# A change to a kernel

A Trainium2 kernel in raw Bass. Each change is traced through the code before it is run; then its result is given, and at the end why.

## The inputs

From the reference program:

~~~python
kernel_name = 'mk_cond_seq_d2_seqx_r4_2eda0f'
~~~

The reference program's inputs, by name, type and shape:

~~~text
x: float32 [128, 64, 256]
itok_B_0_2: int32 [128]
itok_B_0_15: int32 [128]
L0_cond_w1_nr: float32 [256, 256]
L0_cond_b1_nr: float32 [256]
L0_cond_w2_nr: float32 [256, 256]
L0_cond_b2_nr: float32 [256]
L0_cond_w1_tsr: float32 [256, 256]
L0_cond_b1_tsr: float32 [256]
L0_cond_w2_tsr: float32 [256, 256]
L0_cond_b2_tsr: float32 [256]
L0_cond_w1_sr: float32 [256, 512]
L0_cond_b1_sr: float32 [512]
L0_cond_w2_sr: float32 [512, 256]
L0_cond_b2_sr: float32 [256]
L0_cond_w3_sr: float32 [256, 256]
L0_cond_b3_sr: float32 [256]
L0_cond_gamma: float32 [256]
L0_cond_beta: float32 [256]
L1_cond_down_W: float32 [64, 256]
L1_cond_down_b: float32 [64]
L1_cond_up_W: float32 [256, 64]
L1_cond_up_b: float32 [256]
L1_cond_expert_W: float32 [16, 64, 64]
L1_cond_expert_b: float32 [16, 64]
L1_cond_domain_emb: float32 [16, 64]
L1_cond_ln_gamma: float32 [256]
L1_cond_ln_beta: float32 [256]
~~~

## The kernel

This version passes the check below. Parts that the changes do not touch are left out, as marked.

~~~python
from contextlib import ExitStack
import concourse.bass as bass
from concourse import mybir
F32 = mybir.dt.float32
F32R = mybir.dt.float32r
I32 = mybir.dt.int32
ALU = mybir.AluOpType
ACT = mybir.ActivationFunctionType
AX = mybir.AxisListType
P = 128
EPS = 1e-5
# ... lines 12 to 23 stand in the diff
    TT = N // P
    S_MIN = B // G
    S_MAX = S_MIN + KINDS - 1
    POS = (S_MAX + 1) * G
    WIDTH = POS + 6 * G
    assert B == P and 2 * T == P and 2 * A == P and TT == 2 and KC == 2
    assert out.shape[0] == B + KINDS * (G - 1)
    with ExitStack() as ctx:
        def sb(name, shape, dt=F32):
            return ctx.enter_context(nc.sbuf_tensor(name, shape, dt))
        def ps(name, shape):
# ... lines 35 to 71 stand in the diff
        ones2 = sb("ones2", [2, P], F32R)
        seq_no = sb("seq_no", [P, 1])
        pos_no = sb("pos_no", [P, POS])
        sc = sb("sort_scratch", [P, 40])
        kind1 = sb("kind_onehot", [P, KINDS])
        start = sb("kind_start", [P, KINDS + 1])
        nslot_i = sb("kind_slots_i", [P, KINDS], I32)
        nslot_s = sb("kind_slots_s", [P, KINDS], I32)
        table_at = sb("table_at", [P, 1])
        kind_no = sb("kind_no", [P, 1])
        place = sb("place", [P, POS])
        below = sb("below", [P, POS])
        pad = sb("pad_scratch", [1, 4, POS])
        IDS = sb("ids", [1, 4, WIDTH], I32)
        BND = sb("bounds", [1, KINDS], I32)
        BE = sb("expert_const", [A + 1, TE])
        CH = sb("const_hi", [TE, H], F32R)
        CL = sb("const_lo", [TE, H], F32R)
        T1 = sb("table_hi", [P, TE * H], F32R)
        T2 = sb("table_lo", [A + 2, TE * H], F32R)
        mhalf = sb("minus_half", [P, TT])
        XF = [sb(f"x{p}", [P, G, T, KC]) for p in range(2)]
        XH = [sb(f"x_hi{p}", [P, G, T, KC], F32R) for p in range(2)]
        XL = [sb(f"x_lo{p}", [P, G, T, KC], F32R) for p in range(2)]
        h1 = sb("h1", [P, 2 * KC, N])
        h1h = sb("h1_hi", [P, 2 * KC, N], F32R)
        h1l = sb("h1_lo", [P, 2 * KC, N], F32R)
        h2 = sb("h2", [P, KC, N])
        h2h = sb("h2_hi", [P, KC, N], F32R)
        h2l = sb("h2_lo", [P, KC, N], F32R)
        ZN = sb("zn", [P, TT, H])
        YT = [sb(f"yt{p}", [P, KC, N]) for p in range(2)]
        GF = [sb(f"gelu_f{p}", [P, N]) for p in range(2)]
        S = [sb(f"stack{p}", [P, TT, 3, T], F32R) for p in range(2)]
        X2 = [sb(f"stack_hi{p}", [A + 2, TT, 3, T], F32R) for p in range(2)]
        N2 = [sb(f"n{p}", [P, TT, H]) for p in range(2)]
        O = [sb(f"o{p}", [P, TT, H]) for p in range(2)]
        ST = [[sb(f"st{n}{p}", [P, TT, 6]) for p in range(2)] for n in range(2)]
        MV = [[sb(f"mv{n}{p}", [P, TT, 2]) for p in range(2)] for n in range(2)]
        VE = [[sb(f"ve{n}{p}", [P, TT]) for p in range(2)] for n in range(2)]
        RS = [[sb(f"rs{n}{p}", [P, TT]) for p in range(2)] for n in range(2)]
        NM = [[sb(f"nm{n}{p}", [P, TT]) for p in range(2)] for n in range(2)]
        H0 = ps("ps_h0", [P, 2, N])
        H1 = ps("ps_h1", [P, 2, N])
        ZP = [ps(f"ps_z{p}", [P, TT, H]) for p in range(2)]
        TP = ps("ps_t", [P, KC, N])
# ... lines 118 to 130 stand in the diff
        s_zero_last = sem("s_zero_last")
        s_placed = sem("s_placed")
        s_weights = sem("s_weights")
        s_rank = sem("s_rank")
# ... lines 135 to 137 left out
        s_const_ps = sem("s_const_ps")
        s_ct = sem("s_ct")
        s_ct_in = sem("s_ct_in")
        s_lb = sem("s_lb")
        s_lb_low = sem("s_lb_low")
        s_fold = sem("s_fold")
        s_fold_hi = sem("s_fold_hi")
        s_fold_lo = sem("s_fold_lo")
        s_stack = sem("s_stack")
# ... lines 147 to 175 left out
        s_made = sem("s_made")
        u_ps = sem("u_ps")
        n2_act = sem("n2_act")
        o_mul = sem("o_mul")
# ... lines 180 to 194 stand in the diff
                    yield g - lag
            elif where == MAIN or g >= lag:
                yield g - lag
        def bounds(eng):
            eng.wait_ge(s_load_ids, 1)
            _, v = nc.values_load_multi_w_load_instructions(
                BND[0:1, 0:KINDS], engines=[eng.engine], min_val=0, max_val=S_MAX,
                skip_runtime_bounds_check_because="sums of counts that add up to the number of sequences")
            return v
        def four(eng, row, slot, top):
            _, v = nc.values_load_multi_w_load_instructions(
                IDS[0:1, row, bass.ds(slot * G, G)], engines=[eng.engine], min_val=0, max_val=top,
                skip_runtime_bounds_check_because="the entries are worked out from one-hot sums")
            return v
        def kind_of(eng, slot):
            _, v = nc.values_load_multi_w_load_instructions(
                IDS[0:1, 3, bass.ds(slot * G, 1)], engines=[eng.engine], min_val=0, max_val=OTHER,
                skip_runtime_bounds_check_because="the entries are worked out from one-hot sums")
            return v[0]
        def pair_cols(tile):
            return tile[:, :, 0:3:2, :]
        def flat(ap):
            return ap.rearrange("p a n -> p (a n)")
# ... lines 218 to 228 stand in the diff
                for k in range(G):
                    src = x_feat[bass.ds(ids[k], 1), :, :, :].rearrange("a p t c -> (a p) t c")
                    sp.dma_start(XF[p][:, k, :, :], src).then_inc(ld_x[p], 16)
            n_slots = bounds(sp)[OTHER]
# ... lines 233 to 240 stand in the diff
                for slot in on_slot(sp, g, 4, where, n_slots):
                    sp.wait_ge(st_out[p], 16 * G * (i - 1))
                    sp.sem_inc(out_free, 1)
                for slot in on_slot(sp, g, 3, where, n_slots):
                    q = 1 - p
                    ids = four(sp, 1, slot, out.shape[0] - 1)
                    sp.wait_ge(o_made, slot + 1)
                    for k in range(G):
                        sp.dma_start(out[bass.ds(ids[k], 1), :, :].rearrange("a t n -> (a t) n"),
                                     O[q][T * (k % 2):T * (k % 2) + T, k // 2, :]).then_inc(st_out[q], 16)
        @block.gpsimd
        def _(pool):
            pool.memset(ones[:, :], 1.0)
            pool.memset(ident[:, :], 0.0).then_inc(s_const, 1)
            pool.iota(seq_no[:, :], pattern=[[0, 1]], base=0, channel_multiplier=1,
                      allow_small_or_imprecise_dtypes=True)
            pool.iota(pos_no[:, :], pattern=[[1, POS]], base=0, channel_multiplier=0,
                      allow_small_or_imprecise_dtypes=True).then_inc(s_const, 1)
            pool.wait_ge(s_const, 2)
            pool.affine_select(out=before[:, :], in_=ones[:, :], compare_op=ALU.is_gt, fill=0.0, base=0,
                               pattern=[[1, P]], channel_multiplier=-1)
# ... lines 262 to 283 stand in the diff
                        power(1, slot, q)
                with pool.If(g < b_sr):
                    for slot in on_slot(pool, g, 0, where, n_slots):
                        low(h1l[:, 0:2, :], h1[:, 0:2, :], h1h[:, 0:2, :], h0_full, h0_lo, g)
                        low(h1l[:, 2:4, :], h1[:, 2:4, :], h1h[:, 2:4, :], h1_full, h1_lo, g)
                        last_power()
                        low(h2l[:, :, :], h2[:, :, :], h2h[:, :, :], h2_full, h2_lo, g)
                        power(0, slot, p)
                with pool.Else():
                    for slot in on_slot(pool, g, 0, where, n_slots):
                        low(h2l[:, 0, :], h2[:, 0, :], h2h[:, 0, :], h0_full, h0_lo, g)
                        low(h2l[:, 1, :], h2[:, 1, :], h2h[:, 1, :], h1_full, h1_lo, g)
                    last_power()
                    for slot in on_slot(pool, g, 0, where, n_slots):
                        power(0, slot, p)
        @block.vector
        def _(dve):
            done = [0]
            def step(ins):
                done[0] += 1
# ... lines 304 to 316 stand in the diff
            step(dve.tensor_reduce(sc[:, 4:5], kind1[:, 0:OTHER], AX.X, ALU.add))
            dve.tensor_scalar(kind1[:, OTHER:KINDS], sc[:, 4:5], -1.0, 1.0, ALU.mult, ALU.add).then_inc(s_kinds, 1)
            dve.tensor_scalar(LO, D, 0.0, None, ALU.is_lt)
            dve.tensor_scalar(HI, D, float(E), None, ALU.is_ge)
            step(dve.tensor_scalar(sc[:, 5:6], D, 0.0, float(E), ALU.max, ALU.min))
            step(dve.scalar_tensor_tensor(out=sc[:, 6:7], in0=LO, scalar=float(E), in1=sc[:, 5:6],
                                          op0=ALU.mult, op1=ALU.add))
            step(dve.tensor_tensor(sc[:, 7:8], sc[:, 6:7], HI, ALU.add))
            dve.scalar_tensor_tensor(out=sc[:, 30:31], in0=kind1[:, TSR:TSR + 1], scalar=2.0,
                                     in1=kind1[:, NR:NR + 1], op0=ALU.mult, op1=ALU.add)
            step(dve.tensor_scalar(table_at[:, :], sc[:, 7:8], float(H), None, ALU.mult))
            step(dve.scalar_tensor_tensor(out=kind_no[:, :], in0=kind1[:, OTHER:KINDS], scalar=float(OTHER),
                                          in1=sc[:, 30:31], op0=ALU.mult, op1=ALU.add))
            dve.wait_ge(s_rank, 2)
            step(dve.tensor_scalar(nslot_i[:, :], H1[:, 0, 0:KINDS], float(G - 1), None, ALU.add))
            step(dve.tensor_scalar(nslot_s[:, :], nslot_i[:, :], G.bit_length() - 1, None, ALU.arith_shift_right))
            step(dve.tensor_copy(sc[:, 8:8 + KINDS], nslot_s[:, :]))
            for k in range(KINDS):
                step(dve.tensor_tensor(start[:, k + 1:k + 2], start[:, k:k + 1], sc[:, 8 + k:9 + k], ALU.add))
            dve.tensor_copy(BND[:, :], start[0:1, 1:KINDS + 1])
            step(dve.scalar_tensor_tensor(out=sc[:, 16:16 + KINDS], in0=start[:, 0:KINDS], scalar=float(G),
                                          in1=H0[:, 0, 0:KINDS], op0=ALU.mult, op1=ALU.add))
            step(dve.tensor_tensor(sc[:, 20:20 + KINDS], sc[:, 16:16 + KINDS], kind1[:, :], ALU.mult))
            step(dve.tensor_reduce(sc[:, 24:25], sc[:, 20:20 + KINDS], AX.X, ALU.add))
            dve.wait_ge(s_const, 3)
            dve.tensor_scalar(place[:, :], pos_no[:, :], sc[:, 24:25], None, ALU.is_equal).then_inc(s_placed, 1)
# ... lines 343 to 348 stand in the diff
            step(dve.tensor_tensor(pad[:, 2, :], DP[0:1, 0:POS], pad[:, 1, :], ALU.mult))
            step(dve.tensor_tensor(pad[:, 3, :], pad[:, 1, :], pad[:, 2, :], ALU.subtract))
# ... lines 351 to 372 stand in the diff
                dve.tensor_copy(XH[p][:, :, :, :], XF[p][:, :, :, :]).then_inc(x_hi, 1)
            def input_low(slot, p):
                dve.wait_ge(x_hi, slot + 1)
                dve.tensor_tensor(XL[p][:, :, :, :], XF[p][:, :, :, :], XH[p][:, :, :, :].bitcast(F32),
# ... lines 377 to 390 stand in the diff
                dve.tensor_tensor(T2[0:A, at], flat(bank[0:A, :, :]), T1[0:A, at].bitcast(F32),
                                  ALU.subtract).then_inc(s_fold_lo, 1)
            def statistics(n, bank, slot, p):
                for t in range(TT):
                    dve.bn_stats(ST[n][p][:, t, :], bank[:, t, :]).then_inc(stat[n], 1)
                dve.wait_ge(stat[n], 2 * TT * slot + TT)
                dve.sem_inc(stats_seen, 1)
                for t in range(TT):
                    dve.bn_aggr(MV[n][p][:, t, :], ST[n][p][:, t, :]).then_inc(stat[n], 1)
                dve.wait_ge(stat[n], 2 * TT * slot + 2 * TT)
                dve.tensor_scalar(VE[n][p][:, :], MV[n][p][:, :, 1], EPS, None, ALU.add).then_inc(var[n], 1)
            def minus_mean(n, slot, p):
                dve.wait_ge(rstd[n], slot + 1)
                dve.scalar_tensor_tensor(out=NM[n][p][:, :], in0=MV[n][p][:, :, 0], scalar=-1.0, in1=RS[n][p][:, :],
# ... lines 405 to 411 stand in the diff
                    lo = pair_cols(S[p])[A:P]
                    dve.tensor_tensor(lo, GF[p][A:P, :].rearrange("p (a b t) -> p a b t", a=TT, b=2),
                                      lo.bitcast(F32), ALU.subtract)
                    dve.tensor_copy(pair_cols(X2[p])[0:A], pair_cols(S[p])[0:A].bitcast(F32)).then_inc(s_made, 1)
                for slot in on_slot(dve, g, 3, where, n_slots):
                    minus_mean(1, slot, q)
                for slot in on_slot(dve, g, 0, where, n_slots):
                    dve.wait_ge(z_ps, slot + 1)
                    statistics(0, ZP[p], slot, p)
                for slot in on_slot(dve, g, 3, where, n_slots):
# ... lines 422 to 424 left out
                for slot in on_slot(dve, g, 0, where, n_slots):
                    minus_mean(0, slot, p)
                for slot in on_slot(dve, g, 3, where, n_slots):
                    dve.wait_ge(o_mul, slot + 1)
                    dve.tensor_tensor(O[q][:, :, :], O[q][:, :, :], both(1), ALU.add).then_inc(o_made, 1)
                for slot in on_slot(dve, g, 2, where, n_slots):
                    dve.wait_ge(u_ps, slot + 1)
                    statistics(1, UP[p], slot, p)
                if where == HEAD and g == -1:
                    input_high(1, 0, 1)
                    input_low(1, 1)
                else:
                    for slot in on_slot(dve, g, -2, where, n_slots):
# ... lines 438 to 470 stand in the diff
                for dst, ready in ((high, high_ready), (full, full_ready)):
                    for m in range(n):
                        ins = act.activation(dst[:, m, :], src[m], ACT.Gelu, bias=COL[:, bass.ds(col + m, 1)])
                    ins.then_inc(ready, 1)
            def normalise(n, dst, bank, slot, p, ready):
                act.wait_ge(nmr[n], slot + 1)
                for t in range(TT):
# ... lines 478 to 484 stand in the diff
                        act.wait_ge(h2_ps, g + 1)
                        gelu(h2[:, :, :], h2h[:, :, :], [ZP[p][:, 0, :], ZP[p][:, 1, :]], COL_B2_SR, h2_hi, h2_full)
                for slot in on_slot(act, g, 3, where, n_slots):
                    normalise(1, N2[q], UP[q], slot, q, n2_act)
                for slot in on_slot(act, g, 1, where, n_slots):
                    act.wait_ge(t_ps, slot + 1)
                    for c in range(KC):
                        ins = act.activation(YT[q][:, c, :], TP[:, c, :], ACT.Identity,
                                             bias=COL[:, COL_BETA1 + c:COL_BETA1 + c + 1],
                                             scale=COL[:, COL_G1 + c:COL_G1 + c + 1])
                    ins.then_inc(yt_act, 1)
                with act.If(g + 1 < b_sr):
# ... lines 497 to 500 left out
                with act.Else():
                    for slot in on_slot(act, g, -1, where, n_slots):
# ... lines 503 to 507 left out
                for slot in on_slot(act, g, 1, where, n_slots):
                    act.wait_ge(d_ps, slot + 1)
                    src = DP[:, 0:N].rearrange("p (a b t) -> p a b t", a=TT, b=2)
                    act.activation(pair_cols(S[q]), src, ACT.Gelu, bias=COL[:, COL_DOWN_B:COL_DOWN_B + 1])
                    act.activation(GF[q][A:P, :], DP[A:P, 0:N], ACT.Gelu,
# ... lines 513 to 518 stand in the diff
            pe.wait_ge(s_kinds, 1)
            pe.matmul(H0[:, 0, 0:KINDS], before[:, :], kind1[:, :], start=True, stop=True).then_inc(s_rank, 1)
            pe.matmul(H1[:, 0, 0:KINDS], ones[:, :], kind1[:, :], start=True, stop=True).then_inc(s_rank, 1)
            pe.wait_ge(s_placed, 2)
            pe.matmul(ZP[0][0:1, 0, 0:POS], seq_no[:, :], place[:, :], start=True, stop=True).then_inc(s_ids_ps, 1)
            pe.matmul(DP[0:1, 0:POS], ones[:, 0:1], place[:, :], start=True, stop=True)
            pe.matmul(H0[0:1, 1, 0:POS], table_at[:, :], place[:, :], start=True, stop=True)
# ... lines 526 to 556 stand in the diff
            def residual(bank, source):
                for t in range(TT):
                    for c in range(KC):
                        ins = pe.matmul(bank[:, t, c * P:(c + 1) * P], source(t, c), ident[:, :],
                                        start=(t == 0 and c == 0), stop=False,
                                        is_transpose=True)
                return ins
# ... lines 564 to 566 left out
            def input_tile(p):
                return lambda t, c: flat(XF[p][:, 2 * t:2 * t + 2, :, c])
            def last_layer(kind, highs, lows, p):
                residual(ZP[p], lambda t, c: flat(XF[p][:, 2 * t:2 * t + 2, :, c])).then_inc(x_used, 1)
# ... lines 571 to 587 stand in the diff
                if where == HEAD and slot == 0:
                    pe.wait_ge(s_ct, 1)
                pe.wait_ge(zn_act, slot + 1)
                for c in range(KC):
                    for t in range(TT):
                        ins = pe.transpose(TP[:, c, t * P:(t + 1) * P], ZN[:, t, c * P:(c + 1) * P], ident[:, :])
                ins.then_inc(t_ps, 1)
            def expert(slot, p, where):
                at = four(pe, 2, slot, (TE - 1) * H)
                if where == HEAD and slot == 0:
                    pe.wait_ge(s_ct_in, 32)
                    pe.wait_ge(s_fold_lo, TE // 2)
                    pe.wait_ge(s_stack, 2)
                if where != HEAD or slot >= 2:
                    pe.wait_ge(n2_act, slot - 1)
                residual(UP[p], lambda t, c: YT[p][:, c, t * P:(t + 1) * P])
                pe.wait_ge(s_made, slot + 1)
                for t in range(TT):
                    for d in range(2):
                        for stack, table in ((S[p], T1), (X2[p], T2)):
                            ins = pe.matmul(UP[p][:, t, :], flat(stack[:, t, :, :])[:, d * T:d * T + P],
                                            table[:, bass.ds(at[2 * t + d], H)], start=False,
                                            stop=(table is T2 and t == TT - 1 and d == 1))
                ins.then_inc(u_ps, 1)
            def adapter(g, p, where):
                for slot in on_slot(pe, g, 1, where, n_slots):
# ... lines 614 to 625 stand in the diff
                    pe.wait_ge(zn_act, g - 1)
                for half, (high, low) in enumerate(((h0_hi, h0_lo), (h1_hi, h1_lo))):
                    chunks = (2 * half, 2 * half + 1)
# ... lines 629 to 650 stand in the diff
                        pe.wait_ge(h0_hi, g + 1)
                        pe.wait_ge(h1_hi, g + 1)
                    def lows():
                        pe.wait_ge(h0_lo, g + 1)
                        pe.wait_ge(h1_lo, g + 1)
                    last_layer(kind, highs, lows, p)
                adapter(g, p, where)
# ... lines 658 to 668 stand in the diff
                    pe.wait_ge(s_zero_last, 1)
                if where == HEAD and g == 1:
                    for name in W:
# ... lines 672 to 685 stand in the diff
                        by_next_kind(g, q, where, lambda: finish_other(g, p, where))
# ... lines 687 to 695 stand in the diff
    from concourse.bass_utils import run_bass_kernel_spmd as run
    v = {k: np.ascontiguousarray(a) for k, a in inputs.items()}
    x = v["x"]
# ... lines 699 to 724 stand in the diff
    for name, a in data.items():
        a = np.ascontiguousarray(a)
        arrays[f"in_{name}"] = a
        args.append(nc.dram_tensor(f"in_{name}", a.shape, mybir.dt.from_np(a.dtype), kind="ExternalInput").ap())
    args.append(nc.dram_tensor("out_0", (B + PADDING, T, H), F32, kind="ExternalOutput").ap())
    conditioned_layers(nc, *args)
    r = run(nc, [arrays], core_ids=[0])
    return r.results[0]["out_0"][:B]
~~~

## The check

Each version is built for the chip and then run in the instruction-level simulator with its race detector on. The run must end, and the outputs must be finite and agree with the reference within bounds. A version can fail by a data race, a semaphore race, a deadlock, NaN or inf, wrong values, a read of memory that it has not written, or a refusal by the build. The simulator fills memory that was never written with NaN and refuses most reads of bytes that still belong to an earlier tile.

## Change 1, to the kernel above

~~~diff
--- before.py
+++ after.py
@@ -12,12 +12,11 @@
 SR, NR, TSR, OTHER = range(4)
 KINDS = 4
 COL_B2_SR, COL_B1_NR, COL_B1_TSR, COL_B1_SR, COL_G1, COL_BETA1, COL_DOWN_B, COLS = 0, 2, 4, 6, 10, 12, 14, 15
-def conditioned_layers(nc, x_feat, cond, dom, w1_nr, w2_nr, w1_tsr, w2_tsr, w1_sr, w2_sr, w3_sr,
-                       cols, last_b, gain2, down_t, up_b1, expert_t, expert_b_t, emb_t, out):
+def conditioned_layers(nc, x_feat, cond_dom, w1_sr, w2_sr, w1_two, last_w, last_b, per_feature, per_unit, out):
     B, _, T, KC = x_feat.shape
     H = KC * P
-    A = down_t.shape[-1]
-    E = expert_t.shape[1]
+    A = per_unit.shape[0] - 1
+    E = (per_unit.shape[1] - H) // (2 + 2 * A)
     TE = E + 2
     G = 4
     N = G * T
@@ -35,37 +34,25 @@
             return ctx.enter_context(nc.psum_tensor(name, shape, F32))
         def sem(name):
             return ctx.enter_context(nc.semaphore(name))
-        W_DRAM = {"w1_sr": w1_sr, "w2_sr": w2_sr, "w3_sr": w3_sr, "w1_nr": w1_nr, "w2_nr": w2_nr,
-                  "w1_tsr": w1_tsr, "w2_tsr": w2_tsr}
-        LAST = {"w3_sr": SR, "w2_nr": NR, "w2_tsr": TSR}
-        W, WH, WL = {}, {}, {}
-        for name, w in W_DRAM.items():
-            if name in LAST:
-                continue
-            shape = [P, w.shape[0] // P, w.shape[1]]
-            W[name] = sb(name + "_sb", shape)[:, :, :]
-            WH[name] = sb(name + "_hi", shape, F32R)[:, :, :]
-            WL[name] = sb(name + "_lo", shape, F32R)[:, :, :]
-        last_f = sb("last_sb", [P, KINDS, KC, H])
-        last_hi = sb("last_hi", [P, KINDS * KC * H], F32R)
-        last_lo = sb("last_lo", [P, KINDS * KC * H], F32R)
-        for name, kind in LAST.items():
-            at = slice(kind * KC * H, (kind + 1) * KC * H)
-            W[name] = last_f[:, kind, :, :]
-            WH[name] = last_hi[:, at].rearrange("p (c n) -> p c n", c=KC)
-            WL[name] = last_lo[:, at].rearrange("p (c n) -> p c n", c=KC)
-        COL = sb("col_sb", [P, COLS])
+        W_DRAM = {"w1_sr": w1_sr, "w2_sr": w2_sr, "last": last_w, "w1_two": w1_two}
+        W_COLS = {name: w.shape[1] for name, w in W_DRAM.items()}
+        LW = KC * H
+        W = {n: sb(n + "_sb", [P, c]) for n, c in W_COLS.items()}
+        WH = {n: sb(n + "_hi", [P, c + LW * (n == "last")], F32R) for n, c in W_COLS.items()}
+        WL = {n: sb(n + "_lo", [P, c + LW * (n == "last")], F32R) for n, c in W_COLS.items()}
+        FEAT = sb("per_feature_sb", [P, COLS + KC * 2 * A + 2 * H])
+        COL = FEAT[:, 0:COLS]
+        DD = FEAT[:, COLS:COLS + KC * 2 * A].rearrange("p (c m) -> p c m", c=KC)
+        G2 = FEAT[:, COLS + KC * 2 * A:].rearrange("p (v n) -> p v n", v=2)
+        UNIT = sb("per_unit_sb", [A + 1, H + 2 * E + TE * 2 * A])
+        UPB = UNIT[:, 0:H]
+        EB = UNIT[0:A, H:H + E]
+        EM = UNIT[0:A, H + E:H + 2 * E]
+        EXP = UNIT[0:A, H + 2 * E:].rearrange("p (e m) -> p e m", e=TE)
         LB = sb("last_b_sb", [1, KINDS, TT, H])
         LBH = sb("last_b_hi", [2, KINDS * TT * H], F32R)
         LBL = sb("last_b_lo", [1, KINDS * TT * H], F32R)
-        G2 = sb("gain2_sb", [P, 2, H])
-        DD = sb("down_dup", [P, KC, 2, A])
-        UPB = sb("up_b_sb", [A + 1, H])
-        EXP = sb("expert_sb", [A, TE, 2, A])
-        EB = sb("expert_b_sb", [A, E])
-        EM = sb("emb_sb", [A, E])
-        CONDI = sb("cond_i", [P, 1], I32)
-        DOMI = sb("dom_i", [P, 1], I32)
+        IDI = sb("ids_i", [P, 2], I32)
         ident = sb("ident", [P, P])
         before = sb("before", [P, P])
         ones = sb("ones", [P, P])
@@ -118,13 +105,12 @@
         DP = ps("ps_d", [P, 2 * N])
         UP = [ps(f"ps_u{p}", [P, TT, H]) for p in range(2)]
         s_ids_in = sem("s_ids_in")
-        s_col_in = sem("s_col_in")
+        s_feat_in = sem("s_feat_in")
         s_lb_in = sem("s_lb_in")
-        s_g2_in = sem("s_g2_in")
         s_w_in = {n: sem("in_" + n) for n in W}
         s_wh = {n: sem("hi_" + n) for n in W}
         s_wl = {n: sem("lo_" + n) for n in W}
-        s_e_in = sem("s_e_in")
+        s_unit_in = sem("s_unit_in")
         s_const = sem("s_const")
         s_prep = sem("s_prep")
         s_kinds = sem("s_kinds")
@@ -180,15 +166,22 @@
         o_made = sem("o_made")
         HEAD, MAIN, TAIL = "head", "main", "tail"
         HEAD_STEPS = 4
+        PAIRS = 3
+        assert 3 * PAIRS * 2 == TE
         TAIL_START = S_MIN - S_MIN % 2 - 2
         LAST_STEP = S_MAX + 4
-        def steps(eng):
+        def steps(eng, n_slots, last_lag):
             for g in range(-1, HEAD_STEPS):
                 yield g, g // 2, g % 2, HEAD
-            for first, last, where in ((HEAD_STEPS, TAIL_START, MAIN), (TAIL_START, LAST_STEP + 1, TAIL)):
-                with eng.Fori(first // 2, last // 2) as i:
-                    for p in range(2):
-                        yield 2 * i + p, i, p, where
+            with eng.Fori(HEAD_STEPS // 2, TAIL_START // 2) as i:
+                for p in range(2):
+                    yield 2 * i + p, i, p, MAIN
+            with eng.Fori(TAIL_START // 2, (LAST_STEP + 1) // 2) as i:
+                for p in range(2):
+                    with eng.If(2 * i + p < n_slots + last_lag):
+                        yield 2 * i + p, i, p, TAIL
+        def pairs(where, g):
+            return range(PAIRS * (g + 1), PAIRS * (g + 2)) if where == HEAD and g < 2 else ()
         def on_slot(eng, g, lag, where, n_slots):
             if where == TAIL:
                 with eng.If(g < n_slots + lag):
@@ -218,11 +211,9 @@
         block = ctx.enter_context(nc.Block())
         @block.sync
         def _(sp):
-            sp.dma_start(CONDI[:, :], cond).then_inc(s_ids_in, 16)
-            sp.dma_start(DOMI[:, :], dom).then_inc(s_ids_in, 16)
+            sp.dma_start(IDI[:, :], cond_dom).then_inc(s_ids_in, 16)
             for name in W:
-                sp.dma_start(W[name],
-                             W_DRAM[name].rearrange("(c p) n -> p c n", p=P)).then_inc(s_w_in[name], 16)
+                sp.dma_start(W[name][:, :], W_DRAM[name]).then_inc(s_w_in[name], 16)
             def load(slot, p, tile_free):
                 ids = four(sp, 0, slot, B - 1)
                 tile_free()
@@ -233,8 +224,13 @@
             for p in range(2):
                 load(p, p, lambda: None)
             sp.sem_inc(out_free, 2)
+            sp.wait_ge(s_lb, 1)
+            sp.dma_start(LBH[1:2, :].bitcast(F32), LBL[:, :].bitcast(F32)).then_inc(s_lb_low, 16)
+            sp.wait_ge(s_ct, 1)
+            sp.dma_start(T2[A:A + 1, :].bitcast(F32), CH[:, :].bitcast(F32)).then_inc(s_ct_in, 16)
+            sp.dma_start(T2[A + 1:A + 2, :].bitcast(F32), CL[:, :].bitcast(F32)).then_inc(s_ct_in, 16)
             sp.wait_ge(s_ids, 1)
-            for g, i, p, where in steps(sp):
+            for g, i, p, where in steps(sp, n_slots, 4):
                 if not (where == HEAD and g < 0):
                     for slot in on_slot(sp, g, -2, where, n_slots):
                         load(slot, p, lambda: sp.wait_ge(x_used, g + 1))
@@ -262,22 +258,19 @@
             pool.affine_select(out=ident[:, :], in_=ident[:, :], compare_op=ALU.not_equal, fill=1.0, base=0,
                                pattern=[[-1, P]], channel_multiplier=1)
             pool.memset(mhalf[:, :], -0.5).then_inc(s_const, 1)
-            def low_half(name):
+            for name in W:
+                cut = slice(0, W_COLS[name])
                 pool.wait_ge(s_wh[name], 1)
-                pool.tensor_tensor(WL[name], W[name], WH[name].bitcast(F32),
+                pool.tensor_tensor(WL[name][:, cut], W[name][:, :], WH[name][:, cut].bitcast(F32),
                                    ALU.subtract).then_inc(s_wl[name], 1)
-            low_half("w1_sr")
-            n_slots_all = bounds(pool)
-            b_sr, n_slots = n_slots_all[SR], n_slots_all[OTHER]
-            for name in ("w2_sr", "w3_sr", "w1_nr", "w2_nr", "w1_tsr", "w2_tsr"):
-                low_half(name)
+            b_sr, _, _, n_slots = bounds(pool)
             def low(dst, full, high, made, ready, g):
                 pool.wait_ge(made, g + 1)
                 pool.tensor_tensor(dst, full, high.bitcast(F32), ALU.subtract).then_inc(ready, 1)
             def power(n, slot, p):
                 pool.wait_ge(var[n], slot + 1)
                 pool.tensor_tensor(RS[n][p][:, :], VE[n][p][:, :], mhalf[:, :], ALU.pow).then_inc(rstd[n], 1)
-            for g, i, p, where in steps(pool):
+            for g, i, p, where in steps(pool, n_slots, 3):
                 q = 1 - p
                 def last_power():
                     for slot in on_slot(pool, g, 3, where, n_slots):
@@ -304,13 +297,19 @@
                 ins.then_inc(s_prep, 1)
                 dve.wait_ge(s_prep, done[0])
             C, D, LO, HI = sc[:, 0:1], sc[:, 1:2], sc[:, 2:3], sc[:, 3:4]
-            for half in (last_hi, last_lo):
-                ins = dve.memset(half[:, OTHER * KC * H:].bitcast(F32), 0.0)
+            for half in (WH["last"], WL["last"]):
+                ins = dve.memset(half[:, OTHER * LW:].bitcast(F32), 0.0)
             ins.then_inc(s_zero_last, 1)
+            for p in range(2):
+                dve.memset(S[p][:, :, :, :].bitcast(F32), 0.0)
+                step(dve.memset(X2[p][:, :, :, :].bitcast(F32), 0.0))
+                dve.memset(X2[p][A:A + 2, :, 0:3:2, :].bitcast(F32), 1.0).then_inc(s_stack, 1)
+            dve.memset(BE[A:A + 1, :], 1.0)
+            dve.memset(ones2[:, :].bitcast(F32), 1.0)
+            dve.memset(LB[:, OTHER, :, :], 0.0)
             dve.memset(start[:, 0:1], 0.0)
-            dve.wait_ge(s_ids_in, 32)
-            step(dve.tensor_copy(C, CONDI[:, :]))
-            dve.tensor_copy(D, DOMI[:, :])
+            dve.wait_ge(s_ids_in, 16)
+            step(dve.tensor_copy(sc[:, 0:2], IDI[:, :]))
             dve.tensor_scalar(kind1[:, SR:SR + 1], C, 2.0, None, ALU.is_equal)
             dve.tensor_scalar(kind1[:, NR:NR + 1], C, 0.0, None, ALU.is_equal)
             step(dve.tensor_scalar(kind1[:, TSR:TSR + 1], C, 1.0, None, ALU.is_equal))
@@ -343,6 +342,14 @@
             dve.tensor_scalar(below[:, :], pos_no[:, :], sc[:, 24:25], None, ALU.is_gt).then_inc(s_placed, 1)
             dve.wait_ge(s_ids_ps, 1)
             dve.tensor_copy(IDS[:, 0, 0:POS], ZP[0][0:1, 0, 0:POS]).then_inc(s_load_ids, 1)
+            dve.wait_ge(s_unit_in, 16)
+            dve.tensor_tensor(BE[0:A, 0:E], EB, EM, ALU.add)
+            dve.tensor_copy(BE[0:A, E:E + 1], EM[:, 0:1])
+            dve.tensor_copy(BE[0:A, E + 1:E + 2], EM[:, E - 1:E])
+            for e in (E, E + 1):
+                for d in range(2):
+                    last = dve.tensor_copy(EXP[:, e, d * A:(d + 1) * A], ident[0:A, 0:A])
+            last.then_inc(s_weights, 1)
             dve.wait_ge(s_ids_ps, 2)
             step(dve.tensor_scalar(pad[:, 0, :], H1[0:1, 1, 0:POS], -1.0, float(B), ALU.mult, ALU.add))
             step(dve.tensor_tensor(pad[:, 1, :], pad[:, 0, :], pos_no[0:1, :], ALU.add))
@@ -351,22 +358,6 @@
             step(dve.tensor_tensor(IDS[:, 1, 0:POS], ZP[0][0:1, 0, 0:POS], pad[:, 3, :], ALU.add))
             dve.tensor_copy(IDS[:, 3, 0:POS], TP[0:1, 1, 0:POS])
             dve.tensor_copy(IDS[:, 2, 0:POS], H0[0:1, 1, 0:POS]).then_inc(s_ids, 1)
-            dve.wait_ge(s_e_in, 80)
-            dve.tensor_tensor(BE[0:A, 0:E], EB[:, :], EM[:, :], ALU.add)
-            dve.tensor_copy(BE[0:A, E:E + 1], EM[:, 0:1])
-            dve.tensor_copy(BE[0:A, E + 1:E + 2], EM[:, E - 1:E])
-            dve.memset(BE[A:A + 1, :], 1.0)
-            for e in (E, E + 1):
-                for d in range(2):
-                    last = dve.tensor_copy(EXP[:, e, d, :], ident[0:A, 0:A])
-            last.then_inc(s_weights, 1)
-            dve.wait_ge(s_lb_in, 32)
-            dve.memset(ones2[:, :].bitcast(F32), 1.0)
-            lb = LB[:, :, :, :].rearrange("p k t n -> p (k t n)")
-            step(dve.memset(LB[:, OTHER, :, :], 0.0))
-            step(dve.tensor_copy(LBH[0:1, :], lb))
-            dve.tensor_tensor(LBL[:, :], lb, LBH[0:1, :].bitcast(F32),
-                              ALU.subtract).then_inc(s_lb, 1)
             n_slots = bounds(dve)[OTHER]
             def input_high(slot, i, p):
                 dve.wait_ge(ld_x[p], 16 * G * (i + 1))
@@ -377,14 +368,14 @@
                                   ALU.subtract).then_inc(x_lo, 1)
             input_high(0, 0, 0)
             input_low(0, 0)
+            dve.wait_ge(s_lb_in, 16)
+            lb = LB[:, :, :, :].rearrange("p k t n -> p (k t n)")
+            step(dve.tensor_copy(LBH[0:1, :], lb))
+            dve.tensor_tensor(LBL[:, :], lb, LBH[0:1, :].bitcast(F32), ALU.subtract).then_inc(s_lb, 1)
             dve.wait_ge(s_const_ps, 1)
             step(dve.tensor_copy(CH[:, :], TP[0:TE, 0, :]))
             dve.tensor_tensor(CL[:, :], TP[0:TE, 0, :], CH[:, :].bitcast(F32), ALU.subtract).then_inc(s_ct, 1)
-            for p in range(2):
-                step(dve.memset(S[p][:, :, :, :].bitcast(F32), 0.0))
-                step(dve.memset(X2[p][:, :, :, :].bitcast(F32), 0.0))
-                dve.memset(X2[p][A:A + 2, :, 0:3:2, :].bitcast(F32), 1.0).then_inc(s_stack, 1)
-            for j in range(TE // 2):
+            def table_low(j):
                 bank = UP[j % 2]
                 at = slice(2 * H * j, 2 * H * (j + 1))
                 dve.wait_ge(s_fold_hi, j + 1)
@@ -405,7 +396,7 @@
                                          op0=ALU.mult, op1=ALU.mult).then_inc(nmr[n], 1)
             def both(row):
                 return G2[:, row, :].unsqueeze(1).to_broadcast([P, TT, H])
-            for g, i, p, where in steps(dve):
+            for g, i, p, where in steps(dve, n_slots, 3):
                 q = 1 - p
                 for slot in on_slot(dve, g, 2, where, n_slots):
                     dve.wait_ge(g_act, slot + 1)
@@ -438,33 +429,21 @@
                         input_high(slot, i + 1, p)
                     for slot in on_slot(dve, g, -2, where, n_slots):
                         input_low(slot, p)
+                for j in pairs(where, g):
+                    table_low(j)
         @block.scalar
         def _(act):
-            for d in range(2):
-                act.dma_start(EXP[:, 0:E, d, :], expert_t).then_inc(s_e_in, 16)
-            for dst, src in ((UPB[:, :], up_b1), (EB[:, :], expert_b_t), (EM[:, :], emb_t)):
-                act.dma_start(dst, src).then_inc(s_e_in, 16)
-            act.dma_start(COL[:, :], cols).then_inc(s_col_in, 16)
-            for t in range(TT):
-                act.dma_start(LB[:, 0:OTHER, t, :], last_b).then_inc(s_lb_in, 16)
-            for d in range(2):
-                act.dma_start(DD[:, :, d, :], down_t).then_inc(s_col_in, 16)
-            act.dma_start(G2[:, :, :], gain2.partition_broadcast(P)).then_inc(s_g2_in, 16)
-            def high_half(name):
+            act.dma_start(UNIT[:, 0:per_unit.shape[1]], per_unit).then_inc(s_unit_in, 16)
+            act.dma_start(FEAT[:, :], per_feature).then_inc(s_feat_in, 16)
+            act.dma_start(LB[:, 0:OTHER, :, :], last_b).then_inc(s_lb_in, 16)
+            for name in W:
                 act.wait_ge(s_w_in[name], 16)
-                act.copy(WH[name], W[name]).then_inc(s_wh[name], 1)
-            for name in W:
-                high_half(name)
-            for j in range(TE // 2):
+                act.copy(WH[name][:, 0:W_COLS[name]], W[name][:, :]).then_inc(s_wh[name], 1)
+            def table_high(j):
                 bank = UP[j % 2]
                 act.wait_ge(s_fold, j + 1)
                 act.copy(T1[:, 2 * H * j:2 * H * (j + 1)], flat(bank[:, :, :])).then_inc(s_fold_hi, 1)
-            act.wait_ge(s_lb, 1)
-            act.dma_start(LBH[1:2, :].bitcast(F32), LBL[:, :].bitcast(F32)).then_inc(s_lb_low, 16)
-            act.wait_ge(s_ct, 1)
-            act.dma_start(T2[A:A + 1, :].bitcast(F32), CH[:, :].bitcast(F32)).then_inc(s_ct_in, 16)
-            act.dma_start(T2[A + 1:A + 2, :].bitcast(F32), CL[:, :].bitcast(F32)).then_inc(s_ct_in, 16)
-            act.wait_ge(s_col_in, 48)
+            act.wait_ge(s_feat_in, 16)
             b_sr, b_nr, b_tsr, n_slots = bounds(act)
             def gelu(full, high, src, col, high_ready, full_ready):
                 n = len(src)
@@ -478,7 +457,7 @@
                     ins = act.activation(dst[:, t, :], bank[:, t, :], ACT.Identity, bias=NM[n][p][:, t:t + 1],
                                          scale=RS[n][p][:, t:t + 1])
                 ins.then_inc(ready, 1)
-            for g, i, p, where in steps(act):
+            for g, i, p, where in steps(act, n_slots, 3):
                 q = 1 - p
                 for slot in on_slot(act, g, 0, where, n_slots):
                     with act.If(g < b_sr):
@@ -513,6 +492,8 @@
                                    bias=COL[A:P, COL_DOWN_B:COL_DOWN_B + 1]).then_inc(g_act, 1)
                 for slot in on_slot(act, g, 0, where, n_slots):
                     normalise(0, ZN, ZP[p], slot, p, zn_act)
+                for j in pairs(where, g):
+                    table_high(j)
         @block.tensor
         def _(pe):
             pe.wait_ge(s_const, 3)
@@ -526,31 +507,32 @@
             pe.matmul(TP[0:1, 1, 0:POS], kind_no[:, :], place[:, :], start=True, stop=True)
             pe.matmul(H1[0:1, 1, 0:POS], ones[:, 0:1], below[:, :], start=True, stop=True).then_inc(s_ids_ps, 1)
             pe.wait_ge(s_weights, 1)
-            pe.matmul(TP[0:TE, 0, :], BE[:, :], UPB[:, :], start=True, stop=True).then_inc(s_const_ps, 1)
-            for j in range(TE // 2):
-                bank = UP[j % 2]
-                if j >= 2:
-                    pe.wait_ge(s_fold_lo, j - 1)
-                for e in range(2):
-                    ins = pe.matmul(bank[:, e, :], flat(EXP[:, 2 * j + e, :, :]), UPB[0:A, :], start=True, stop=True)
-                ins.then_inc(s_fold, 1)
+            pe.matmul(TP[0:TE, 0, :], BE[:, :], UPB, start=True, stop=True).then_inc(s_const_ps, 1)
             pe.wait_ge(s_ids, 1)
             b_sr, b_nr, b_tsr, n_slots = bounds(pe)
             def products(out_ap, lhs, rhs, first, last):
                 for n, (a, b) in enumerate(((0, 0), (0, 1), (1, 0))):
                     ins = pe.matmul(out_ap, lhs[a], rhs[b], start=first and n == 0, stop=last and n == 2)
                 return ins
-            def weight(name, c, cut):
-                return WH[name][:, c, cut], WL[name][:, c, cut]
+            def table_pair(j):
+                bank = UP[j % 2]
+                if j >= 2:
+                    pe.wait_ge(s_fold_lo, j - 1)
+                for e in range(2):
+                    ins = pe.matmul(bank[:, e, :], EXP[:, 2 * j + e, :], UPB[0:A, :], start=True, stop=True)
+                ins.then_inc(s_fold, 1)
+            def weight(name, row, width, c, m):
+                at = slice((row + c) * width + m * P, (row + c) * width + (m + 1) * P)
+                return WH[name][:, at], WL[name][:, at]
             def weights_ready(where, slot, *names):
                 if where == HEAD and slot < 2:
                     for name in names:
                         pe.wait_ge(s_wl[name], 1)
-            def first_layer(name, g, p, per_bank):
+            def first_layer(name, row, g, p, per_bank):
                 for m in range(2 * per_bank):
                     bank, ready = ((H0, h0_ps), (H1, h1_ps))[m // per_bank]
                     for c in range(KC):
-                        ins = products(bank[:, m % per_bank, :], weight(name, c, slice(m * P, (m + 1) * P)),
+                        ins = products(bank[:, m % per_bank, :], weight(name, row, 2 * per_bank * P, c, m),
                                        (flat(XH[p][:, :, :, c]), flat(XL[p][:, :, :, c])), c == 0, c == KC - 1)
                     if m % per_bank == per_bank - 1:
                         ins.then_inc(ready, 1)
@@ -571,17 +553,17 @@
                 pe.matmul(flat(ZP[p][:, :, :]), ones2[:, :], LBH[:, bass.ds(kind * (TT * H), TT * H)],
                           start=False, stop=False)
                 def rows(half, c):
-                    return half[:, bass.ds(kind * (KC * H) + c * H, H)]
+                    return half[:, bass.ds(kind * LW + c * H, H)]
                 highs()
                 for t in range(TT):
                     for c in range(KC):
-                        for half in (last_hi, last_lo):
+                        for half in (WH["last"], WL["last"]):
                             pe.matmul(ZP[p][:, t, :], h2h[:, c, t * P:(t + 1) * P], rows(half, c),
                                       start=False, stop=False)
                 lows()
                 for t in range(TT):
                     for c in range(KC):
-                        ins = pe.matmul(ZP[p][:, t, :], h2l[:, c, t * P:(t + 1) * P], rows(last_hi, c),
+                        ins = pe.matmul(ZP[p][:, t, :], h2l[:, c, t * P:(t + 1) * P], rows(WH["last"], c),
                                         start=False, stop=(t == TT - 1 and c == KC - 1))
                 ins.then_inc(z_ps, 1)
             def transposes(slot, where):
@@ -614,12 +596,12 @@
                     transposes(slot, where)
                 for slot in on_slot(pe, g, 2, where, n_slots):
                     expert(slot, p, where)
-            def start_layer_0(name, g, q, per_bank, where):
+            def start_layer_0(name, row, g, q, per_bank, where):
                 for slot in on_slot(pe, g, -1, where, n_slots):
                     weights_ready(where, g + 1, name)
                     pe.wait_ge(x_hi, g + 2)
                     pe.wait_ge(x_lo, g + 2)
-                    first_layer(name, g, q, per_bank)
+                    first_layer(name, row, g, q, per_bank)
             def finish_sr(g, p, where):
                 weights_ready(where, g, "w2_sr")
                 if where != HEAD or g >= 2:
@@ -629,22 +611,22 @@
                     pe.wait_ge(high, g + 1)
                     for m in range(KC):
                         for c in chunks:
-                            for n, w in enumerate(weight("w2_sr", c, slice(m * P, (m + 1) * P))):
+                            for n, w in enumerate(weight("w2_sr", 0, H, c, m)):
                                 pe.matmul(ZP[p][:, m, :], w, h1h[:, c, :], start=(m == c == n == 0), stop=False)
                     pe.wait_ge(low, g + 1)
                     for m in range(KC):
                         for c in chunks:
-                            ins = pe.matmul(ZP[p][:, m, :], WH["w2_sr"][:, c, m * P:(m + 1) * P], h1l[:, c, :],
+                            ins = pe.matmul(ZP[p][:, m, :], weight("w2_sr", 0, H, c, m)[0], h1l[:, c, :],
                                             start=False, stop=(m == KC - 1 and c == 2 * KC - 1))
                 ins.then_inc(h2_ps, 1)
                 adapter(g, p, where)
-                weights_ready(where, g, "w3_sr")
+                weights_ready(where, g, "last")
                 pe.wait_ge(h2_full, g + 1)
                 last_layer(SR, lambda: None, lambda: pe.wait_ge(h2_lo, g + 1), p)
             def finish_other(g, p, where):
                 for slot in on_slot(pe, g, 0, where, n_slots):
                     kind = kind_of(pe, slot)
-                    weights_ready(where, g, "w2_nr", "w2_tsr")
+                    weights_ready(where, g, "last")
                     if where != HEAD or g >= 2:
                         pe.wait_ge(zn_act, g - 1)
                     def highs():
@@ -658,11 +640,11 @@
             def by_next_kind(g, q, where, before):
                 with pe.If(g + 1 < b_nr):
                     before()
-                    start_layer_0("w1_nr", g, q, 1, where)
+                    start_layer_0("w1_two", 0, g, q, 1, where)
                 with pe.Else():
                     before()
-                    start_layer_0("w1_tsr", g, q, 1, where)
-            for g, i, p, where in steps(pe):
+                    start_layer_0("w1_two", KC, g, q, 1, where)
+            for g, i, p, where in steps(pe, n_slots, 2):
                 q = 1 - p
                 if where == HEAD and g == 0:
                     pe.wait_ge(s_lb_low, 16)
@@ -672,14 +654,14 @@
                         pe.wait_ge(s_wl[name], 1)
                 if where == HEAD and g < 0:
                     with pe.If(b_sr > 0):
-                        start_layer_0("w1_sr", g, q, 2, where)
+                        start_layer_0("w1_sr", 0, g, q, 2, where)
                     with pe.Else():
                         by_next_kind(g, q, where, lambda: None)
                 else:
                     with pe.If(g < b_sr):
                         finish_sr(g, p, where)
                         with pe.If(g + 1 < b_sr):
-                            start_layer_0("w1_sr", g, q, 2, where)
+                            start_layer_0("w1_sr", 0, g, q, 2, where)
                         with pe.Else():
                             by_next_kind(g, q, where, lambda: None)
                     with pe.Else():
@@ -687,9 +669,11 @@
                 for slot in on_slot(pe, g, 1, where, n_slots):
                     pe.wait_ge(yt_act, slot + 1)
                     for c in range(KC):
-                        ins = pe.matmul(DP[:, 0:N], flat(DD[:, c, :, :]), YT[q][:, c, :],
+                        ins = pe.matmul(DP[:, 0:N], DD[:, c, :], YT[q][:, c, :],
                                         start=(c == 0), stop=(c == KC - 1))
                     ins.then_inc(d_ps, 1)
+                for j in pairs(where, g):
+                    table_pair(j)
 def kernel(**inputs):
     import numpy as np
     import concourse.bacc as bacc
@@ -699,26 +683,37 @@
     B, T, H = x.shape
     KC = H // P
     PADDING = 3 * KINDS
-    def halves(name):
+    def vector(name):
         return v[name].reshape(-1, P).T
-    down_b = v["L1_cond_down_b"]
+    def weights(*names):
+        return np.concatenate([v[n].reshape(-1, P, v[n].shape[1]).transpose(1, 0, 2).reshape(P, -1) for n in names],
+                              axis=1)
+    def every_row(a, rows=P):
+        return np.broadcast_to(a.reshape(1, -1), (rows, a.size))
+    up = v["L1_cond_up_W"].T
+    A, E = v["L1_cond_down_W"].shape[0], v["L1_cond_expert_W"].shape[0]
+    down = v["L1_cond_down_W"].T.reshape(KC, P, A).transpose(1, 0, 2)
+    down_b = v["L1_cond_down_b"].reshape(A, 1)
+    expert = v["L1_cond_expert_W"].transpose(1, 0, 2)
+    last_b = np.stack([v["L0_cond_b3_sr"], v["L0_cond_b2_nr"], v["L0_cond_b2_tsr"]])
+    per_unit = np.zeros((A + 1, H + 2 * E + 2 * A * E), np.float32)
+    per_unit[A, 0:H] = v["L1_cond_up_b"]
+    per_unit[0:A] = np.concatenate([up, v["L1_cond_expert_b"].T, v["L1_cond_domain_emb"].T,
+                                    np.concatenate([expert, expert], axis=2).reshape(A, -1)], axis=1)
     data = {
         "x_feat": x.reshape(B, T, KC, P).transpose(0, 3, 1, 2),
-        "cond": v["itok_B_0_2"].reshape(B, 1),
-        "dom": v["itok_B_0_15"].reshape(B, 1),
-        "w1_nr": v["L0_cond_w1_nr"], "w2_nr": v["L0_cond_w2_nr"],
-        "w1_tsr": v["L0_cond_w1_tsr"], "w2_tsr": v["L0_cond_w2_tsr"],
-        "w1_sr": v["L0_cond_w1_sr"], "w2_sr": v["L0_cond_w2_sr"], "w3_sr": v["L0_cond_w3_sr"],
-        "cols": np.concatenate([halves("L0_cond_b2_sr"), halves("L0_cond_b1_nr"), halves("L0_cond_b1_tsr"),
-                                halves("L0_cond_b1_sr"), halves("L0_cond_gamma"), halves("L0_cond_beta"),
-                                np.concatenate([down_b, down_b]).reshape(P, 1)], axis=1),
-        "last_b": np.stack([v["L0_cond_b3_sr"], v["L0_cond_b2_nr"], v["L0_cond_b2_tsr"]])[None],
-        "gain2": np.stack([v["L1_cond_ln_gamma"], v["L1_cond_ln_beta"]]),
-        "down_t": v["L1_cond_down_W"].T.reshape(KC, P, -1).transpose(1, 0, 2),
-        "up_b1": np.concatenate([v["L1_cond_up_W"].T, v["L1_cond_up_b"][None]], axis=0),
-        "expert_t": v["L1_cond_expert_W"].transpose(1, 0, 2),
-        "expert_b_t": v["L1_cond_expert_b"].T,
-        "emb_t": v["L1_cond_domain_emb"].T,
+        "cond_dom": np.stack([v["itok_B_0_2"], v["itok_B_0_15"]], axis=1),
+        "w1_sr": weights("L0_cond_w1_sr"),
+        "w2_sr": weights("L0_cond_w2_sr"),
+        "w1_two": weights("L0_cond_w1_nr", "L0_cond_w1_tsr"),
+        "last_w": weights("L0_cond_w3_sr", "L0_cond_w2_nr", "L0_cond_w2_tsr"),
+        "last_b": np.stack([last_b, last_b], axis=1)[None],
+        "per_feature": np.concatenate([
+            vector("L0_cond_b2_sr"), vector("L0_cond_b1_nr"), vector("L0_cond_b1_tsr"), vector("L0_cond_b1_sr"),
+            vector("L0_cond_gamma"), vector("L0_cond_beta"), np.concatenate([down_b, down_b], axis=0),
+            np.concatenate([down, down], axis=2).reshape(P, -1),
+            every_row(v["L1_cond_ln_gamma"]), every_row(v["L1_cond_ln_beta"])], axis=1),
+        "per_unit": per_unit,
     }
     nc = bacc.Bacc("TRN2", target_bir_lowering=False, num_devices=1)
     arrays, args = {}, []
~~~

### Trace

1. The hunks, in order.
   - Signature and derived sizes: `A`, `E` now come from `per_unit`.
   - SBUF: `W`, `WH`, `WL` become flat. `FEAT`, `UNIT`, `IDI` replace small buffers.
   - Semaphores: `s_feat_in`, `s_unit_in` replace `s_col_in`, `s_g2_in`, `s_e_in`.
   - `steps` gains `n_slots`, `last_lag` and an `If` in the tail. `pairs` is new.
   - SP: one ids load, flat weight loads, and the `LBH`, `T2` copies moved from ACT.
   - Pool: one loop of low halves, then `bounds`.
   - DVE: memsets moved to the front, the `BE`/`EXP` block moved before the id arithmetic, `LB` split moved after `input_low(0, 0)`, `table_low` put into the steps.
   - ACT: three loads, and `table_high` in the steps.
   - PE: `table_pair` in the steps, flat weight slices.
   - Host: packed arrays.

2. Sizes. `2 * T == P` and `2 * A == P` give T = 64, A = 64; G = 4, N = 256, KC = 2, H = 256. `assert 3 * PAIRS * 2 == TE` gives TE = 18, E = 16. `per_unit` has H + 2E + 2AE = 256 + 32 + 2048 = 2336 columns, and (2336 - 256) // 130 = 16, so E is right. `UNIT` has 256 + 32 + 18*128 = 2592 columns; the DMA fills 2336 and DVE fills experts 16 and 17 in the last 256. `FEAT` has 15 + 256 + 512 = 783 columns, matching the host concatenation. No buffer grows, and the space question closes.

3. Weight slices. Does `weight("w1_two", KC, 128, c, m)` reach TSR? The host lays each matrix out as [P, c, n], with NR first. NR takes 2*128 columns and TSR starts at row 2, so (2 + c)*128 is right with one m per bank. For `w1_sr` the width is 2*2*128 = 512, columns c*512 + m*128. For `w2_sr` the width is H. `WH["last"]` has 3*LW + LW columns; the fourth is zeroed by DVE, guarded by `pe.wait_ge(s_zero_last, 1)`. The two `last_b` copies form [1, 3, 2, 256], the shape of `LB[:, 0:OTHER, :, :]`. This closes.

4. Who writes before who reads? `UPB` and `EXP` reach PE by `s_unit_in` to DVE to `s_weights`. `COL` reaches ACT by `act.wait_ge(s_feat_in, 16)`; `DD` reaches PE after `yt_act`, which ACT raises after that wait. `G2` rides the same DMA, and DVE reads `both(1)` after the slot's ACT work. Any use of `s_g2_in` in left-out lines cannot be seen. `LB`'s zeroed kind and the DMA part are disjoint, and `s_lb_in` precedes the split. `s_ids_in` now reaches 16 from one DMA, matching its wait.

5. Can the moved tables deadlock? `pairs` gives 0..2 at g = -1, 3..5 at g = 0, 6..8 at g = 1. At g = -1 PE does pairs 0 and 1 freely, and pair 2 waits `s_fold_lo >= 1`. ACT does `table_high` after the first layer's gelu, whose PE work is already issued; DVE does `table_low` after `input_low(1, 1)`, whose load SP issued before any new wait. At g = 0, j = 5 waits `s_fold_lo >= 4`: DVE reaches `table_low(3)` after `z_ps`, which PE gives before its pairs, and after slot 2's input, which SP loads after `x_used`. At g = 1 the last wait is `s_fold_lo >= 7`, reached likewise. `expert` first runs at g = 2 behind `pe.wait_ge(s_fold_lo, TE // 2)` = 9. SP waits `s_lb`, then `s_ct`, and DVE raises them in that order. No cycle appears.

6. Are the `UP` banks safe? `bank = UP[j % 2]`; [2, 256] fp32 is one 2 KiB bank. PE rewrites it only after `s_fold_lo` for j - 2, DVE reads after `s_fold_hi`, and ACT after `s_fold`. The accesses alternate strictly.

7. Does the tail `If` skip work? The largest lags are 4 on SP, 3 on DVE, ACT and Pool, and 2 on PE. These equal each `last_lag`, so nothing wanted is skipped.

8. The DVE block move removes an order. Formerly DVE ran
   `dve.tensor_copy(IDS[:, 3, 0:POS], TP[0:1, 1, 0:POS])`
   and raised `s_ids` before the block ending in `last.then_inc(s_weights, 1)`. PE waits `s_weights` and then does
   `pe.matmul(TP[0:TE, 0, :], BE[:, :], UPB, start=True, ...)`.
   So the write to `TP` used to follow the read of `TP`. Now `s_weights` is raised right after the `IDS[:, 0]` copy, before `dve.wait_ge(s_ids_ps, 2)`.

9. Do the two accesses share a bank? `TP = ps("ps_t", [P, KC, N])` is 2*256*4 = 2048 bytes per partition, one bank by its size. The matmul writes partitions 0..17 of the first half; DVE reads partition 0 of the second half, all in quadrant 0. The bytes are disjoint, so the values survive in a byte-wise view, and `start=True` clears bits, not data. The Trainium skill's PSUM page says two engines touching one bank and quadrant at once raise `PSUM_COLLISION`, disjoint columns included, and asks for semaphores by bank and quadrant.

10. Does anything else order them? After `s_weights`, PE waits for nothing before the `TP` matmul. DVE, between `s_weights` and the `TP` read, waits only for `s_ids_ps` at 2 (PE's earlier matmuls) and for its own `s_prep` steps. `s_const_ps` is awaited by DVE only after the read, and PE awaits `s_ids` only after the matmul. The pair is unordered in both directions. The timings come close too: DVE has about five short steps before the read, while the fp32 matmul streams 256 columns.

11. Other readers in that window: `H1[0:1, 1]`, `DP`, `ZP[0]` and `H0` are read before `s_ids`, and PE rewrites those only after `pe.wait_ge(s_ids, 1)`. Only `TP` lost its guard. The later `CH` read follows `s_const_ps`, and `transposes` at slot 0 waits `s_ct`.

12. Weighing. The packing, table schedule and tail guards hold. The one fault found is the unordered PE write and DVE read of the single `TP` bank, a PSUM bank conflict. Its bytes are disjoint, so it is reported only if accesses are judged by bank; if not, the version would pass. The forecast is a data race at `TP`.

Verdict before the run: it fails with a data race (chance of passing: 36 in 100).

### Result

The version failed with a data race.

~~~text
PsumBankConflict: PSUM bank conflict (core 0): DVE READ(ps_t) and the earlier PE WRITE(ps_t) both use PSUM bank 4, partitions 0-31, and nothing orders them: the earlier instruction is PE instruction #8 and engine DVE is only synchronized with PE instructions through #7.
Prior Instruction I-2246 :  PE Matmult wait:S[s_weights]>=1 out=[dt.float32@ps_t_set:[[512, 18], [1, 256]]] in=[dt.float32@per_unit_sb_set:[[2592, 65], [1, 256]], dt.float32@expert_const_set:[[18, 65], [1, 18]]] start_tensor_calc=True stop_tensor_calc=True tile_size=(128, 32) tile_position=(0, 0)  update:S[s_const_ps]++1
Current Instruction I-1078 : DVE TensorCopy wait:S[s_prep]>=25 out=[dt.int32@ids_set+504:[[672, 1], [1, 144]]] in=[dt.float32@ps_t_set+256:[[512, 1], [1, 144]]] 
~~~

## Trying a fix

Steps 8 to 10 found this fault. The write is I-2246, PE instruction #8, after `s_weights`; the read is I-1078, the DVE copy into `IDS[:, 3]`, in bank 4. The repair can put that read first. Waiting for `s_ids` before the matmul does so and keeps the DVE block's move.

~~~diff
--- before.py
+++ after.py
@@ -508,6 +508,6 @@
             pe.matmul(H1[0:1, 1, 0:POS], ones[:, 0:1], below[:, :], start=True, stop=True).then_inc(s_ids_ps, 1)
             pe.wait_ge(s_weights, 1)
+            pe.wait_ge(s_ids, 1)
             pe.matmul(TP[0:TE, 0, :], BE[:, :], UPB, start=True, stop=True).then_inc(s_const_ps, 1)
-            pe.wait_ge(s_ids, 1)
             b_sr, b_nr, b_tsr, n_slots = bounds(pe)
             def products(out_ap, lhs, rhs, first, last):
~~~

DVE raises `s_ids` with the last of its copies from these banks, after the `TP` read, so the matmul now follows it. DVE reaches that point needing only `s_ids_ps` at 2, raised by PE beforehand, and waits for `s_const_ps` only later, so no cycle arises. No count or space changes. What remains is a second fault hidden behind this one, in the moved table schedule or the left-out lines; that risk is moderate. Chance of passing: 83 in 100.

The patched version passed the check.

The run confirms that waiting for `s_ids` first removes the conflict; the patched version was not run on a chip. The patch cures the fault and gives up the overlap of the constant matmul with the DVE reads. Placing the `TP` read behind `s_ids_ps` at 2 but before `last.then_inc(s_weights, 1)` would also serve. "needing only `s_ids_ps` at 2" holds only from `s_weights` on: before that DVE also passes other waits, among them `dve.wait_ge(s_unit_in, 16)`, fed by ACT's load, which closes no cycle.

## Why change 1 failed

The rule is in the message and in the Trainium skill's PSUM page: conflicts go by bank and 32-partition quadrant, not by bytes. Before the change, DVE raised `s_weights` after its `TP` read, so the same wait also kept the constant matmul behind it. A chip would be exposed too: that page measures a TensorE write overlapping a VectorE read as an error with wrong data, if the two meet in time.

The trace in hindsight. The forecast was right. Steps 8 to 10 decided it, and they hold. The result settles the doubt of step 12, whether accesses are judged by bank: they are. Step 3 is false in its numbers for `w1_two`: `first_layer` passes `2 * per_bank * P` = 256 as the width, not 128, so NR takes 2*256 = 512 columns and a TSR slice starts at (2 + c)*256 + m*128. Its finding that the slices reach TSR still holds, and the patched version passes with them. Step 4 left the use of `s_g2_in` to lines not printed. Step 5's absence of a deadlock, on partly omitted lines, is backed by the patched version ending its run.

To carry over. When a block that raises a semaphore is moved earlier on its engine, list every PSUM read and write that it now comes before and that the semaphore used to protect, and compare them with the waiting engine's next PSUM accesses by bank and quadrant, not by bytes. A pair that shares both needs something that orders it again, such as another wait or the read placed before the increment, or else one of the two accesses in another bank or quadrant.
